# A change to a kernel

A Trainium2 kernel in raw Bass. Each change is traced through the code before it is run; then its result is given, and at the end why.

## The inputs

From the reference program:

~~~python
kernel_name = 'mk_audio_tower_d2_tok_audfeat512_r4_27d2d0'
~~~

The reference program's inputs, by name, type and shape:

~~~text
x: float32 [64, 375, 2]
L0_tok_W: float32 [256, 128]
L0_tok_b: float32 [128]
L0_tok_gamma: float32 [128]
L0_tok_beta: float32 [128]
L0_attn_proxy: float32 [16, 128]
L0_ffn_W_q: float32 [128, 1024]
L0_ffn_keys: float32 [8, 64, 2, 64]
L0_ffn_down_embed: float32 [16384, 128]
L0_ffn_up_embed: float32 [16384, 128]
L1_attn_We1: float32 [512, 128]
L1_attn_be1: float32 [512]
L1_attn_We2: float32 [128, 512]
L1_attn_be2: float32 [128]
L1_attn_Wk1: float32 [512, 128]
L1_attn_bk1: float32 [512]
L1_attn_Wk2: float32 [256, 512]
L1_attn_bk2: float32 [256]
L1_ffn_gate_w: float32 [128, 8]
L1_ffn_gate_b: float32 [8]
L1_ffn_w1: float32 [8, 128, 256]
L1_ffn_b1: float32 [8, 256]
L1_ffn_w2: float32 [8, 256, 128]
L1_ffn_b2: float32 [8, 128]
~~~

## The kernel

This version passes the check below. Parts that the changes do not touch are left out, as marked.

~~~python
from contextlib import ExitStack
import concourse.bass as bass
from concourse import mybir
F32 = mybir.dt.float32
ALU = mybir.AluOpType
ACT = mybir.ActivationFunctionType
AX = mybir.AxisListType
D = 128
CLIPS, PATCHES = 64, 4
BLOCK = 128
TILES = CLIPS * PATCHES // 128
PROXIES = 16
HEADS, KEYS, DKEY, TOPK = 8, 64, 64, 16
GROUPS, GHEADS = 2, 4
WEIGHED = ((0, 4), (4, 6), (6, 8))
HIDDEN = 512
CH = HIDDEN // 128
EXPERTS, FCH = 8, 2
NORMS = 5
TOK_EPS, LN_EPS = 1e-3, 1e-5
REMOVED = -3.4028234663852886e38
TAKEN = 3.0e38
RECTS = [(i, max(i, 1), TOPK // (i + 1)) for i in (0, 1, 2, 4, 8)]
PAIRS = sum(ni * nj for _, ni, nj in RECTS)
FIRST = dict(w=2 * D, tok_b=D)
CONST = dict(ident=128, gamma=D, beta=D, causal=128, proxy=PROXIES)
LATER = dict(clip=128, down=PAIRS, be1=CH, bk1=CH, bk2=2, b1=EXPERTS * FCH, gate=EXPERTS)
ROWS = dict(up=D, b2=D, be2=D, gate_b=EXPERTS)
MLPW = dict(we1=HIDDEN, wk1=HIDDEN, we2=CH * D, wk2=CH * 2 * D)
def columns(pack):
    at, out = 0, {}
# ... lines 32 to 35 left out
def build(nc, patches_in, first_in, const_in, later_in, rows_in, keyw_in, mlpw_in, w1_in, w2_in, out):
    with ExitStack() as ctx:
        def sb(name, shape):
            return ctx.enter_context(nc.sbuf_tensor(name, shape, F32))
        def bank(name):
            return ctx.enter_context(nc.psum_tensor(name, [128, 512], F32))
        def sem(name):
            return ctx.enter_context(nc.semaphore(name))
# ... lines 44 to 61 left out
        causal, proxy_t = const[:, CC["causal"]], const[:, CC["proxy"]]
# ... lines 63 to 70 left out
        keymat = sb("keymat", [128, HEADS, 2, KEYS])
        stats = sb("stats", [128, TILES, NORMS, 6])
# ... lines 73 to 78 left out
        xt = sb("xt", [128, TILES, 4, 128])
# ... lines 80 to 83 left out
        prods_t = sb("prods_t", [PROXIES, TILES, 128])
        mix_t = sb("mix_t", [PROXIES, TILES, 128])
        att_t = sb("att_t", [128, TILES, 128])
        scores = sb("scores", [128, TILES, HEADS, 2, KEYS])
# ... lines 88 to 116 left out
        hid = sb("hid", [128, TILES, EXPERTS, FCH, 128])
        acc = sb("acc", [128, TILES, EXPERTS + 1, D])
        busy = ctx.enter_context(nc.sbuf_tensor("busy", [128, 256], mybir.dt.bfloat16))
        chain = [bank(f"chain{t}") for t in range(TILES)]
        wide = [bank(f"wide{i}") for i in range(6)]
        patches_s = [sem(f"patches_in{t}") for t in range(TILES)]
        keyw_s = [sem(f"keyw_in{b}") for b in range(2)]
        first_in_s, const_s, later_s, rows_s, mlpw_s, w1_s, w2_s, stored = (
            sem(n) for n in ("first_in", "const_in", "later_in", "rows_in", "mlpw_in",
                             "w1_in", "w2_in", "stored"))
        consts_set, proxy_q_ready, busy_set = sem("consts_set"), sem("proxy_q_ready"), sem("busy_set")
        keymat_done, keymat_ready = sem("keymat_done"), sem("keymat_ready")
        stats_ready, var_ready, lnvar_ready, rstd_ready, h_ready, xn_ready, xt_done, xt_ready = (
            each(n) for n in ("stats_ready", "var_ready", "lnvar_ready", "rstd_ready", "h_ready",
                              "xn_ready", "xt_done", "xt_ready"))
# ... lines 132 to 156 left out
            "gate_left_ready", "gate_exp_ready", "gate_w_ready", "gate_sum", "gate_inv",
            "gate_t_done", "gate_t_ready", "b2_done", "hid_done", "expert_done",
            "gate_raw_ready", "b2_ready"))
        hid_ready = [sem(f"hid_ready{n}") for n in ("_even", "_odd")]
        acc_ready = each("acc_ready")
        score_bank = [[wide[0], wide[1]], [wide[2], wide[3]]]
        fold_bank = [wide[2], wide[3]]
        down_bank = wide[4]
        mlp_bank = [(wide[4], chain[t], wide[5]) for t in range(TILES)]
        hid_bank = [wide[0:2], wide[0:2] + wide[4:6]]
        expert_bank = wide[2:4]
        block = ctx.enter_context(nc.Block())
        @block.sync
        def _(sp):
# ... lines 171 to 207 left out
            def divide(t, n):
                hs = slice(*WEIGHED[n])
                pool.wait_ge(inv16_ready, len(WEIGHED) * t + n + 1)
                pool.tensor_tensor(
                    share[:, t, hs, :], chosen[:, t, hs, :],
                    inv16[:, t, hs].unsqueeze(2).to_broadcast([128, hs.stop - hs.start, PAIRS]),
                    ALU.mult).then_inc(share_ready[n], 1)
# ... lines 215 to 220 left out
        def _(pe):
            def stay_warm(n, bank=wide[5]):
                for _ in range(n):
                    nc.tensor.matmul(bank[:, 0:256], busy[:, 0:128], busy[:, :],
                                     start=True, stop=True)
# ... lines 226 to 244 left out
            def turn_x(t, n):
                pe.wait_ge(xn_ready[t], n + 1)
                nc.tensor.transpose(chain[t][:, 128:256], xn[:, t, n, :], ident)\
                    .then_inc(xt_done[t], 1)
            def proxy_products(t):
                pe.wait_ge(xt_ready[t], 1)
                if t == 0:
                    pe.wait_ge(proxy_q_ready, 1)
                nc.tensor.matmul(chain[t][:, 256:256 + PROXIES], xt[:, t, 0, :], proxy_q[:, :],
                                 start=True, stop=True)
                nc.tensor.matmul(chain[t][0:PROXIES, 384:512], proxy_t, xt[:, t, 0, :],
                                 start=True, stop=True).then_inc(prods_done, 1)
            def turn_mix(t):
                pe.wait_ge(mix_ready, t + 1)
                nc.tensor.transpose(chain[t][0:PROXIES, 0:128], mix[:, t, :], ident)\
                    .then_inc(mix_t_done, 1)
            def proxy_attention(t):
                pe.wait_ge(prods_t_ready, t + 1)
                pe.wait_ge(mix_t_ready, t + 1)
                nc.tensor.matmul(chain[t][:, 128:256], prods_t[:, t, :], mix_t[:, t, :],
                                 start=True, stop=True).then_inc(att_done, 1)
            def proxy_output(t):
                pe.wait_ge(att_ready, t + 1)
                nc.tensor.matmul(chain[t][:, 256:384], att_t[:, t, :], xn[:, t, 0, :],
                                 start=True, stop=True).then_inc(att_out, 1)
            def key_scores(t):
                pe.wait_ge(xt_ready[t], 2)
                for b in range(2):
                    if t == 0:
                        pe.wait_ge(keymat_ready, b + 1)
                    nc.tensor.matmul(
                        score_bank[t][b][:, :], xt[:, t, 1, :],
                        keymat[:, b * GHEADS:(b + 1) * GHEADS, :, :].rearrange("f h a k -> f (h a k)"),
                        start=True, stop=True).then_inc(scores_done, 1)
                if t == 0:
                    pe.wait_ge(later_s, 16)
                nc.tensor.matmul(down_bank[0:PAIRS, t * 128:(t + 1) * 128], later[:, LC["down"]],
                                 xt[:, t, 1, :], start=True, stop=True).then_inc(down_done, 1)
            def sum_heads(t, n):
                h0, h1 = WEIGHED[n]
# ... lines 285 to 290 left out
            def expert_up(t):
                pe.wait_ge(expert_t_ready, t + 1)
                if t == 0:
                    pe.wait_ge(rows_s, 16)
                nc.tensor.matmul(chain[t][:, 256:384], expert_t[:, t, :], rows[0:PAIRS, RC["up"]],
                                 start=True, stop=True).then_inc(up_done, 1)
# ... lines 297 to 329 left out
            def turn_clip(t):
                pe.wait_ge(clip_ready, t + 1)
                nc.tensor.transpose(chain[t][:, 128:256], clip_p[:, t, :], ident)\
                    .then_inc(clip_t_done, 1)
            def clip_output(t):
                pe.wait_ge(clip_t_ready, t + 1)
                pe.wait_ge(embs_ready, t + 1)
                nc.tensor.matmul(chain[t][:, 256:384], clip_t[:, t, :], embs[:, t, :],
                                 start=True, stop=True).then_inc(clip_out, 1)
            def gate_logits(t):
                pe.wait_ge(xt_ready[t], 4)
                nc.tensor.matmul(chain[t][:, 0:EXPERTS], ones[0:1, :], rows[0:1, RC["gate_b"]],
                                 start=True, stop=False)
                nc.tensor.matmul(chain[t][:, 0:EXPERTS], xt[:, t, 3, :], later[:, LC["gate"]],
                                 start=False, stop=True).then_inc(gate_done, 1)
            def expert_hidden(t, e):
                banks = hid_bank[t]
                if t == 0 and e == 0:
                    pe.wait_ge(w1_s, 16)
                if e >= len(banks):
                    pe.wait_ge(hid_ready[e % 2], EXPERTS // 2 * t + (e - len(banks)) // 2 + 1)
                for f in range(FCH):
                    last = nc.tensor.matmul(banks[e % len(banks)][:, f * 128:(f + 1) * 128],
                                            w1[:, e, f, :], xt[:, t, 3, :], start=True, stop=True)
                last.then_inc(hid_done, 1)
            def expert_output(t, e):
                if t == 0 and e == 0:
                    pe.wait_ge(w2_s, 16)
                if e >= 2:
                    pe.wait_ge(acc_ready[t], e - 1)
                elif t == 1:
                    pe.wait_ge(acc_ready[0], EXPERTS - 1 + e)
                pe.wait_ge(hid_ready[e % 2], EXPERTS // 2 * t + e // 2 + 1)
                for f in range(FCH):
                    last = nc.tensor.matmul(expert_bank[e % 2][:, 0:D], hid[:, t, e, f, :],
                                            w2[:, e, f, :], start=(f == 0), stop=(f == FCH - 1))
                last.then_inc(expert_done, 1)
            def turn_gate(t):
                pe.wait_ge(gate_w_ready, t + 1)
                nc.tensor.transpose(chain[t][0:EXPERTS, 0:128], gate_w[:, t, :], ident)\
                    .then_inc(gate_t_done, 1)
            def gate_bias(t):
                pe.wait_ge(gate_t_ready, t + 1)
                nc.tensor.matmul(chain[t][:, 384:512], gate_t[:, t, :], rows[0:EXPERTS, RC["b2"]],
                                 start=True, stop=True).then_inc(b2_done, 1)
            pe.wait_ge(busy_set, 1)
            stay_warm(14)
            project(0)
            stay_warm(2)
            project(1)
            stay_warm(8)
            pe.wait_ge(const_s, 16)
            fold_keys(0, 4)
            turn_x(0, 0)
            stay_warm(3)
            proxy_products(0)
            stay_warm(2)
            turn_x(1, 0)
            stay_warm(2)
            turn_mix(0)
            proxy_products(1)
            stay_warm(1)
            proxy_attention(0)
            stay_warm(5)
            proxy_output(0)
            turn_mix(1)
            fold_keys(4, 2)
            proxy_attention(1)
            fold_keys(6, 2)
            proxy_output(1)
            turn_x(0, 1)
            stay_warm(2)
            key_scores(0)
            turn_x(1, 1)
            stay_warm(2)
            key_scores(1)
            pe.wait_ge(gelu_ready, TILES)
            pe.wait_ge(left8_ready, 2)
            stay_warm(14, wide[3])
            sum_heads(0, 0)
            sum_heads(0, 1)
# ... lines 411 to 429 left out
            expert_hidden(0, 0)
            sum_heads(1, 0)
            expert_hidden(0, 1)
            expert_output(0, 0)
            sum_heads(1, 1)
            sum_heads(1, 2)
            expert_hidden(0, 2)
            expert_output(0, 1)
            expert_hidden(0, 3)
            expert_up(1)
            turn_gate(0)
            expert_output(0, 2)
            expert_hidden(0, 4)
            gate_bias(0)
            expert_output(0, 3)
            turn_x(1, 2)
            expert_hidden(0, 5)
            mlp_hidden(1)
            expert_output(0, 4)
            keys_queries(1)
            expert_hidden(0, 6)
            clip_logits(1)
            values(1)
            expert_output(0, 5)
            expert_hidden(0, 7)
            turn_clip(1)
            expert_output(0, 6)
            clip_output(1)
            expert_output(0, 7)
            stay_warm(10, wide[5])
            turn_x(1, 3)
            stay_warm(2, wide[5])
            gate_logits(1)
            for e in range(3):
                expert_hidden(1, e)
            for e in range(EXPERTS):
                if e + 3 < EXPERTS:
                    expert_hidden(1, e + 3)
                expert_output(1, e)
                if e == 1:
                    turn_gate(1)
                if e == 2:
                    gate_bias(1)
        @block.scalar
        def _(act):
            act.dma_start(patches[:, 0, :, :], patches_in[:, 0, :, :]).then_inc(patches_s[0], 16)
            act.dma_start(const[:, :], const_in).then_inc(const_s, 16)
            nc.scalar.preload_act_table_set("natural_log_exp_and_others")
            def inverse_std(t, n):
                act.wait_ge(var_ready[t], n + 1)
                e = 0 if n == 0 else 1
# ... lines 481 to 485 left out
            def keep_xt(t, n):
                act.wait_ge(xt_done[t], n + 1)
                nc.scalar.activation(xt[:, t, n, :], chain[t][:, 128:256], ACT.Copy)\
                    .then_inc(xt_ready[t], 1)
            def proxy_softmax(t):
                act.wait_ge(prod_max, t + 1)
                act.wait_ge(prods_t_ready, t + 1)
                nc.scalar.activation(mix[:, t, :], chain[t][:, 256:256 + PROXIES], ACT.Exp,
                                     bias=negmax[:, t, 0:1], accum_out=total[:, t, 0:1])\
                    .then_inc(mix_ready, 1)
            def keep_keymat(b):
                act.wait_ge(keymat_done, GHEADS * (b + 1))
                nc.scalar.activation(
                    keymat[:, b * GHEADS:(b + 1) * GHEADS, :, :].rearrange("f h a k -> f (h a k)"),
                    fold_bank[b][:, :], ACT.Copy).then_inc(keymat_ready, 1)
            def keep_scores(t, b):
                act.wait_ge(scores_done, 2 * t + b + 1)
                for q in range(2):
                    hs = b * GHEADS + 2 * q
                    nc.scalar.activation(
                        scores[:, t, hs:hs + 2, :, :].rearrange("p h a k -> p (h a k)"),
                        score_bank[t][b][:, q * 256:(q + 1) * 256], ACT.Copy)\
                        .then_inc(scores_ready, 1)
            def expert_gelu(t):
                act.wait_ge(down_done, TILES)
                nc.scalar.activation(gelu[:, t, :], down_bank[0:PAIRS, t * 128:(t + 1) * 128],
                                     ACT.Gelu).then_inc(gelu_ready, 1)
            def pair_exp(t, g):
                act.wait_ge(shifted_ready, GROUPS * t + g + 1)
                hs = slice(g * GHEADS, (g + 1) * GHEADS)
                nc.scalar.activation(expo[:, t, hs, :], shifted[:, t, hs, :], ACT.Exp)\
                    .then_inc(expo_ready, 1)
            def mlp_relu(t, i):
                to, bias = ((hk, bk1), (he, be1))[i // 2]
                act.wait_ge(mlp_done[i], t + 1)
                for c, u in enumerate(((0, 1), (2, 3), (0, 1, 2, 3))[i]):
                    nc.scalar.activation(to[:, t, u, :], mlp_bank[t][i][:, c * 128:(c + 1) * 128],
                                         ACT.Relu, bias=bias[:, u:u + 1]).then_inc(mlp_ready[i], 1)
            def keep_keys(t):
                act.wait_ge(key_done, t + 1)
                nc.scalar.activation(kq[:, t, 0, :], mlp_bank[t][0][:, 0:128], ACT.Identity,
                                     bias=bk2[:, 0:1]).then_inc(key_ready, 1)
            def keep_queries(t):
                act.wait_ge(query_done, t + 1)
                nc.scalar.activation(kq[:, t, 1, :], mlp_bank[t][1][:, 0:128], ACT.Identity,
                                     bias=bk2[:, 1:2]).then_inc(query_ready, 1)
            def keep_embs(t):
                act.wait_ge(embs_done, t + 1)
                nc.scalar.activation(embs[:, t, :], mlp_bank[t][2][:, 0:D], ACT.Copy)\
                    .then_inc(embs_ready, 1)
            def clip_softmax(t):
                act.wait_ge(logit_max, t + 1)
                nc.scalar.activation(clip_p[:, t, :], logits[:, t, :], ACT.Exp,
                                     bias=negmax[:, t, 1:2], accum_out=total[:, t, 1:2])\
                    .then_inc(clip_ready, 1)
            def keep_clip_t(t):
                act.wait_ge(clip_t_done, t + 1)
                nc.scalar.activation(clip_t[:, t, :], chain[t][:, 128:256], ACT.Copy)\
                    .then_inc(clip_t_ready, 1)
            def gate_softmax(t):
                act.wait_ge(gate_neg_ready, t + 1)
                nc.scalar.activation(gate_exp[:, t, :], gate[:, t, 0:EXPERTS], ACT.Exp,
                                     bias=gate_neg[:, t:t + 1]).then_inc(gate_exp_ready, 1)
            def keep_gate_t(t):
                act.wait_ge(gate_t_done, t + 1)
                nc.scalar.activation(gate_t[:, t, :], chain[t][0:EXPERTS, 0:128], ACT.Copy)\
                    .then_inc(gate_t_ready, 1)
            def expert_relu(t, e):
                act.wait_ge(hid_done, EXPERTS * t + e + 1)
                banks = hid_bank[t]
                for f in range(FCH):
                    unit = e * FCH + f
                    last = nc.scalar.activation(
                        hid[:, t, e, f, :], banks[e % len(banks)][:, f * 128:(f + 1) * 128],
                        ACT.Relu, bias=b1[:, unit:unit + 1])
                last.then_inc(hid_ready[0], 1)
            act.wait_ge(const_s, 16)
            nc.scalar.activation(proxy_q[:, :], proxy_t, ACT.Copy, scale=PROXIES ** -0.5)\
                .then_inc(proxy_q_ready, 1)
            act.wait_ge(consts_set, 3)
            inverse_std(0, 0)
            inverse_std(0, 1)
# ... lines 568 to 574 left out
            inverse_std(0, 2)
            keep_keymat(1)
            keep_xt(0, 1)
            keep_scores(0, 0)
            keep_scores(0, 1)
            inverse_std(1, 2)
            keep_xt(1, 1)
            keep_scores(1, 0)
            keep_scores(1, 1)
            for t in range(TILES):
                expert_gelu(t)
            nc.scalar.preload_act_table_set("natural_log_exp_and_others")
            act.wait_ge(later_s, 16)
            pair_exp(0, 0)
            pair_exp(0, 1)
            inverse_std(0, 3)
# ... lines 591 to 593 left out
            keep_keys(0)
            keep_queries(0)
            pair_exp(1, 0)
            clip_softmax(0)
            keep_embs(0)
            keep_clip_t(0)
            inverse_std(0, 4)
            pair_exp(1, 1)
            keep_xt(0, 3)
            gate_softmax(0)
            expert_relu(0, 0)
            expert_relu(0, 2)
            inverse_std(1, 3)
            keep_gate_t(0)
            expert_relu(0, 4)
            keep_xt(1, 2)
            mlp_relu(1, 0)
            mlp_relu(1, 2)
            keep_keys(1)
            keep_queries(1)
            expert_relu(0, 6)
            clip_softmax(1)
            keep_embs(1)
            keep_clip_t(1)
            inverse_std(1, 4)
            keep_xt(1, 3)
            expert_relu(1, 0)
            gate_softmax(1)
            expert_relu(1, 2)
            keep_gate_t(1)
            expert_relu(1, 4)
            expert_relu(1, 6)
        @block.vector
        def _(dve):
            dve.memset(busy[:, :], 1.0).then_inc(busy_set, 1)
            def moments(t, n, src):
                nc.vector.bn_stats(stats[:, t, n, :], src).then_inc(stats_ready[t], 1)
                dve.wait_ge(stats_ready[t], n + 1)
                nc.vector.bn_aggr(mv[:, t, n, :], stats[:, t, n, :]).then_inc(var_ready[t], 1)
            def normalize(t, n):
                dve.wait_ge(rstd_ready[t], n + 1)
                nc.vector.tensor_scalar(xn[:, t, n - 1, :], h[:, t, n - 1, :], mv[:, t, n, 0:1],
                                        rstd[:, t, n:n + 1], ALU.subtract, ALU.mult)\
                    .then_inc(xn_ready[t], 1)
# ... lines 638 to 647 left out
            def token_out(t):
                dve.wait_ge(centred_ready, t + 1)
                dve.wait_ge(rstd_ready[t], 1)
                nc.vector.scalar_tensor_tensor(h[:, t, 0, :], centred[:, t, :], rstd[:, t, 0:1],
                                               beta, ALU.mult, ALU.add).then_inc(h_ready[t], 1)
            def h_moments(t, n):
                dve.wait_ge(h_ready[t], n)
                moments(t, n, h[:, t, n - 1, :])
            def proxy_max(t):
                dve.wait_ge(prods_done, t + 1)
                nc.vector.tensor_reduce(negmax[:, t, 0:1], chain[t][:, 256:256 + PROXIES],
                                        axis=AX.X, op=ALU.max, negate=True).then_inc(prod_max, 1)
                nc.vector.tensor_copy(prods_t[:, t, :], chain[t][0:PROXIES, 384:512])\
                    .then_inc(prods_t_ready, 1)
            def keep_mix_t(t):
                dve.wait_ge(mix_t_done, t + 1)
# ... lines 664 to 676 left out
            def best_keys(t, hd):
# ... lines 678 to 681 left out
                for a in range(2):
                    dve.wait_ge(best8, 2 * HEADS * t + 2 * hd + a + 1)
                    nc.vector.match_replace(rest[:, t, hd, a, :], best[:, t, hd, a, 0:8],
                                            scores[:, t, hd, a, :], REMOVED).then_inc(rest_ready, 1)
                for a in range(2):
                    dve.wait_ge(rest_ready, 2 * HEADS * t + 2 * hd + a + 1)
                    nc.vector.max(best[:, t, hd, a, 8:16], rest[:, t, hd, a, :]).then_inc(best16, 1)
            def best_pairs(t, h0):
                two = (h0, h0 + 1)
                dve.wait_ge(pairs_ready, len(RECTS) * (GROUPS * t + h0 // GHEADS + 1))
                for hd in two:
                    nc.vector.max(pair_top[:, t, hd, 0:8], pairs[:, t, hd, :]).then_inc(pair8, 1)
                for hd in two:
                    dve.wait_ge(pair8, HEADS * t + hd + 1)
                    nc.vector.match_replace(left8[:, t, hd, :], pair_top[:, t, hd, 0:8],
                                            pairs[:, t, hd, :], REMOVED).then_inc(left8_ready, 1)
                for hd in two:
                    dve.wait_ge(left8_ready, HEADS * t + hd + 1)
                    nc.vector.max(pair_top[:, t, hd, 8:16], left8[:, t, hd, :]).then_inc(pair16, 1)
                for hd in two:
                    dve.wait_ge(pair16, HEADS * t + hd + 1)
                    nc.vector.match_replace(left16[:, t, hd, :], pair_top[:, t, hd, 8:16],
                                            left8[:, t, hd, :], REMOVED).then_inc(left16_ready, 1)
            def pair_weights(t, n):
                h0, h1 = WEIGHED[n]
                hs, at = slice(h0, h1), len(WEIGHED) * t + n + 1
                dve.wait_ge(left16_ready, HEADS * t + h1)
                dve.wait_ge(expo_ready, GROUPS * t + (h1 - 1) // GHEADS + 1)
                nc.vector.scalar_tensor_tensor(chosen[:, t, hs, :], left16[:, t, hs, :], REMOVED,
                                               expo[:, t, hs, :], ALU.is_equal, ALU.mult)\
                    .then_inc(chosen_ready, 1)
                dve.wait_ge(chosen_ready, at)
                nc.vector.tensor_reduce(norm16[:, t, hs], chosen[:, t, hs, :], axis=AX.X, op=ALU.add)\
                    .then_inc(norm16_ready, 1)
                dve.wait_ge(norm16_ready, at)
                nc.vector.reciprocal(inv16[:, t, hs], norm16[:, t, hs]).then_inc(inv16_ready, 1)
            def divide(t, n):
                hs = slice(*WEIGHED[n])
                dve.wait_ge(inv16_ready, len(WEIGHED) * t + n + 1)
                nc.vector.tensor_tensor(
                    share[:, t, hs, :], chosen[:, t, hs, :],
                    inv16[:, t, hs].unsqueeze(2).to_broadcast([128, hs.stop - hs.start, PAIRS]),
                    ALU.mult).then_inc(share_ready[n], 1)
            def expert_mix(t):
                dve.wait_ge(expert_w_done, t + 1)
                if t == 0:
                    dve.wait_ge(gelu_ready, TILES)
                nc.vector.tensor_tensor(expert_t[:, t, :], chain[t][0:PAIRS, 0:128], gelu[:, t, :],
                                        ALU.mult).then_inc(expert_t_ready, 1)
            def add_experts(t):
                dve.wait_ge(up_done, t + 1)
                nc.vector.tensor_tensor(h[:, t, 2, :], chain[t][:, 256:384], h[:, t, 1, :], ALU.add)\
                    .then_inc(h_ready[t], 1)
                h_moments(t, 3)
            def mlp_relu():
                dve.wait_ge(mlp_done[1], 2)
                for c, u in enumerate((2, 3)):
                    nc.vector.tensor_scalar(hk[:, 1, u, :], mlp_bank[1][1][:, c * 128:(c + 1) * 128],
                                            bk1[:, u:u + 1], 0.0, ALU.add, ALU.max)\
                        .then_inc(mlp_ready[1], 1)
            def clip_max(t):
                dve.wait_ge(logits_done, t + 1)
                nc.vector.tensor_tensor(logits[:, t, :], chain[t][:, 0:128], other_clip, ALU.add)\
                    .then_inc(logits_ready, 1)
                dve.wait_ge(logits_ready, t + 1)
                nc.vector.tensor_reduce(negmax[:, t, 1:2], logits[:, t, :], axis=AX.X, op=ALU.max,
                                        negate=True).then_inc(logit_max, 1)
            def add_clip(t):
                dve.wait_ge(clip_ready, t + 1)
                nc.vector.reciprocal(inv[:, t, 1:2], total[:, t, 1:2]).then_inc(clip_inv, 1)
                dve.wait_ge(clip_out, t + 1)
                dve.wait_ge(clip_inv, t + 1)
                nc.vector.scalar_tensor_tensor(h[:, t, 3, :], chain[t][:, 256:384], inv[:, t, 1:2],
                                               h[:, t, 2, :], ALU.mult, ALU.add)\
                    .then_inc(h_ready[t], 1)
                h_moments(t, 4)
            def gate_sort(t):
                dve.wait_ge(gate_done, t + 1)
                nc.vector.tensor_copy(gate[:, t, 0:EXPERTS], chain[t][:, 0:EXPERTS])\
# ... lines 761 to 784 left out
            def expert_relu(t, e):
# ... lines 786 to 789 left out
                    last = nc.vector.tensor_scalar(
                        hid[:, t, e, f, :], banks[e % len(banks)][:, f * 128:(f + 1) * 128],
                        b1[:, unit:unit + 1], 0.0, ALU.add, ALU.max)
                last.then_inc(hid_ready[1], 1)
            def add_expert(t, e):
                dve.wait_ge(expert_done, EXPERTS * t + e + 1)
                before = acc[:, t, e, :]
# ... lines 797 to 801 left out
                    before = acc[:, t, 0, :]
                else:
                    dve.wait_ge(acc_ready[t], e)
                nc.vector.scalar_tensor_tensor(acc[:, t, e + 1, :], expert_bank[e % 2][:, 0:D],
                                               gate_w[:, t, e:e + 1], before, ALU.mult, ALU.add)\
                    .then_inc(acc_ready[t], 1)
            def add_biases(t):
                dve.wait_ge(b2_done, t + 1)
                dve.wait_ge(acc_ready[t], 5)
                nc.vector.tensor_tensor(acc[:, t, 0, :], chain[t][:, 384:512], acc[:, t, 5, :],
                                        ALU.add).then_inc(b2_ready, 1)
# ... lines 813 to 839 left out
            best_pairs(0, 2)
            pair_weights(0, 0)
            best_pairs(0, 4)
            pair_weights(0, 1)
            best_pairs(0, 6)
            pair_weights(0, 2)
            divide(0, 2)
            best_keys(1, 0)
            expert_mix(0)
            best_keys(1, 1)
            add_experts(0)
            best_keys(1, 2)
            normalize(0, 3)
            for hd in range(3, HEADS):
                best_keys(1, hd)
            best_pairs(1, 0)
            clip_max(0)
            best_pairs(1, 2)
            pair_weights(1, 0)
            best_pairs(1, 4)
            add_clip(0)
            best_pairs(1, 6)
            normalize(0, 4)
            pair_weights(1, 1)
            pair_weights(1, 2)
            divide(1, 2)
            gate_sort(0)
            gate_weights(0)
            expert_relu(0, 1)
            add_expert(0, 0)
            expert_mix(1)
            add_expert(0, 1)
            add_experts(1)
            expert_relu(0, 3)
            normalize(1, 3)
            add_expert(0, 2)
            add_expert(0, 3)
            expert_relu(0, 5)
            mlp_relu()
            add_expert(0, 4)
            add_biases(0)
            clip_max(1)
            add_expert(0, 5)
            expert_relu(0, 7)
            add_expert(0, 6)
            add_clip(1)
            add_expert(0, 7)
            normalize(1, 4)
            gate_sort(1)
            expert_relu(1, 1)
            gate_weights(1)
            expert_relu(1, 3)
            for e in range(EXPERTS):
                if e == 5:
                    add_biases(1)
                add_expert(1, e)
                if e in (0, 2):
                    expert_relu(1, e + 5)
def kernel(**inputs):
    import numpy as np
    import concourse.bacc as bacc
# ... lines 901 to 952 left out
    args = [nc.dram_tensor(f"{n}_dram", v.shape, mybir.dt.from_np(v.dtype), kind="ExternalInput").ap()
            for n, v in arrays.items()]
    out = nc.dram_tensor("out_dram", (CLIPS, PATCHES, D), F32, kind="ExternalOutput").ap()
# ... lines 956 to 959 left out
~~~

## The check

Each version is built for the chip and then run in the instruction-level simulator with its race detector on. The run must end, and the outputs must be finite and agree with the reference within bounds. A version can fail by a data race, a semaphore race, a deadlock, NaN or inf, wrong values, a read of memory that it has not written, or a refusal by the build. The simulator fills memory that was never written with NaN and refuses most reads of bytes that still belong to an earlier tile.

## Change 1, to the kernel above

~~~diff
--- before.py
+++ after.py
@@ -157,14 +157,15 @@
             "gate_left_ready", "gate_exp_ready", "gate_w_ready", "gate_sum", "gate_inv",
             "gate_t_done", "gate_t_ready", "b2_done", "hid_done", "expert_done",
             "gate_raw_ready", "b2_ready"))
-        hid_ready = [sem(f"hid_ready{n}") for n in ("_even", "_odd")]
+        hid_ready, odd_ready = sem("hid_ready"), sem("odd_ready")
         acc_ready = each("acc_ready")
-        score_bank = [[wide[0], wide[1]], [wide[2], wide[3]]]
+        score_bank = [(wide[0], wide[1], wide[4], wide[5]), (wide[2], wide[3], wide[0], wide[1])]
         fold_bank = [wide[2], wide[3]]
         down_bank = wide[4]
+        prods_bank = (wide[4], chain[1])
         mlp_bank = [(wide[4], chain[t], wide[5]) for t in range(TILES)]
-        hid_bank = [wide[0:2], wide[0:2] + wide[4:6]]
-        expert_bank = wide[2:4]
+        hid_bank = [wide[0:2], (wide[0], wide[1], wide[4])]
+        expert_bank = [wide[2:4], (wide[2], wide[3], wide[5], chain[0])]
         block = ctx.enter_context(nc.Block())
         @block.sync
         def _(sp):
@@ -252,7 +253,7 @@
                     pe.wait_ge(proxy_q_ready, 1)
                 nc.tensor.matmul(chain[t][:, 256:256 + PROXIES], xt[:, t, 0, :], proxy_q[:, :],
                                  start=True, stop=True)
-                nc.tensor.matmul(chain[t][0:PROXIES, 384:512], proxy_t, xt[:, t, 0, :],
+                nc.tensor.matmul(prods_bank[t][0:PROXIES, 384:512], proxy_t, xt[:, t, 0, :],
                                  start=True, stop=True).then_inc(prods_done, 1)
             def turn_mix(t):
                 pe.wait_ge(mix_ready, t + 1)
@@ -269,15 +270,20 @@
                                  start=True, stop=True).then_inc(att_out, 1)
             def key_scores(t):
                 pe.wait_ge(xt_ready[t], 2)
-                for b in range(2):
-                    if t == 0:
-                        pe.wait_ge(keymat_ready, b + 1)
+                for q in range(HEADS // 2):
+                    if t == 0 and q % 2 == 0:
+                        pe.wait_ge(keymat_ready, q // 2 + 1)
+                    elif t == 1 and q >= 2:
+                        pe.wait_ge(scores_ready, q - 1)
                     nc.tensor.matmul(
-                        score_bank[t][b][:, :], xt[:, t, 1, :],
-                        keymat[:, b * GHEADS:(b + 1) * GHEADS, :, :].rearrange("f h a k -> f (h a k)"),
+                        score_bank[t][q][:, 0:4 * KEYS], xt[:, t, 1, :],
+                        keymat[:, 2 * q:2 * q + 2, :, :].rearrange("f h a k -> f (h a k)"),
                         start=True, stop=True).then_inc(scores_done, 1)
+            def down(t):
                 if t == 0:
                     pe.wait_ge(later_s, 16)
+                    pe.wait_ge(scores_ready, 3)
+                pe.wait_ge(xt_ready[t], 2)
                 nc.tensor.matmul(down_bank[0:PAIRS, t * 128:(t + 1) * 128], later[:, LC["down"]],
                                  xt[:, t, 1, :], start=True, stop=True).then_inc(down_done, 1)
             def sum_heads(t, n):
@@ -342,26 +348,32 @@
                                  start=True, stop=False)
                 nc.tensor.matmul(chain[t][:, 0:EXPERTS], xt[:, t, 3, :], later[:, LC["gate"]],
                                  start=False, stop=True).then_inc(gate_done, 1)
+            def hidden_wait(t, e):
+                if t == 1:
+                    pe.wait_ge(hid_ready, EXPERTS // 2 + e + 1)
+                else:
+                    pe.wait_ge((hid_ready, odd_ready)[e % 2], e // 2 + 1)
             def expert_hidden(t, e):
                 banks = hid_bank[t]
                 if t == 0 and e == 0:
                     pe.wait_ge(w1_s, 16)
                 if e >= len(banks):
-                    pe.wait_ge(hid_ready[e % 2], EXPERTS // 2 * t + (e - len(banks)) // 2 + 1)
+                    hidden_wait(t, e - len(banks))
                 for f in range(FCH):
                     last = nc.tensor.matmul(banks[e % len(banks)][:, f * 128:(f + 1) * 128],
                                             w1[:, e, f, :], xt[:, t, 3, :], start=True, stop=True)
                 last.then_inc(hid_done, 1)
             def expert_output(t, e):
+                banks = expert_bank[t]
                 if t == 0 and e == 0:
                     pe.wait_ge(w2_s, 16)
-                if e >= 2:
-                    pe.wait_ge(acc_ready[t], e - 1)
+                if e >= len(banks):
+                    pe.wait_ge(acc_ready[t], e - len(banks) + 1)
                 elif t == 1:
-                    pe.wait_ge(acc_ready[0], EXPERTS - 1 + e)
-                pe.wait_ge(hid_ready[e % 2], EXPERTS // 2 * t + e // 2 + 1)
+                    pe.wait_ge(acc_ready[0], min(EXPERTS, EXPERTS - 1 + e))
+                hidden_wait(t, e)
                 for f in range(FCH):
-                    last = nc.tensor.matmul(expert_bank[e % 2][:, 0:D], hid[:, t, e, f, :],
+                    last = nc.tensor.matmul(banks[e % len(banks)][:, 0:D], hid[:, t, e, f, :],
                                             w2[:, e, f, :], start=(f == 0), stop=(f == FCH - 1))
                 last.then_inc(expert_done, 1)
             def turn_gate(t):
@@ -373,38 +385,39 @@
                 nc.tensor.matmul(chain[t][:, 384:512], gate_t[:, t, :], rows[0:EXPERTS, RC["b2"]],
                                  start=True, stop=True).then_inc(b2_done, 1)
             pe.wait_ge(busy_set, 1)
-            stay_warm(14)
+            stay_warm(11)
             project(0)
             stay_warm(2)
             project(1)
             stay_warm(8)
             pe.wait_ge(const_s, 16)
-            fold_keys(0, 4)
+            fold_keys(0, 3)
             turn_x(0, 0)
-            stay_warm(3)
+            fold_keys(3, 1)
             proxy_products(0)
-            stay_warm(2)
+            stay_warm(6)
+            turn_mix(0)
             turn_x(1, 0)
             stay_warm(2)
-            turn_mix(0)
+            proxy_attention(0)
             proxy_products(1)
+            fold_keys(4, 2)
             stay_warm(1)
-            proxy_attention(0)
-            stay_warm(5)
             proxy_output(0)
+            fold_keys(6, 2)
             turn_mix(1)
-            fold_keys(4, 2)
+            stay_warm(2)
             proxy_attention(1)
-            fold_keys(6, 2)
+            stay_warm(4)
+            turn_x(0, 1)
             proxy_output(1)
-            turn_x(0, 1)
-            stay_warm(2)
             key_scores(0)
             turn_x(1, 1)
-            stay_warm(2)
+            down(0)
+            down(1)
             key_scores(1)
-            pe.wait_ge(gelu_ready, TILES)
-            pe.wait_ge(left8_ready, 2)
+            pe.wait_ge(scores_ready, HEADS // 2 * TILES)
+            pe.wait_ge(left8_ready, 4)
             stay_warm(14, wide[3])
             sum_heads(0, 0)
             sum_heads(0, 1)
@@ -430,46 +443,46 @@
             expert_hidden(0, 0)
             sum_heads(1, 0)
             expert_hidden(0, 1)
-            expert_output(0, 0)
             sum_heads(1, 1)
             sum_heads(1, 2)
+            expert_output(0, 0)
+            expert_up(1)
             expert_hidden(0, 2)
             expert_output(0, 1)
             expert_hidden(0, 3)
-            expert_up(1)
             turn_gate(0)
+            turn_x(1, 2)
             expert_output(0, 2)
+            mlp_hidden(1)
+            gate_bias(0)
             expert_hidden(0, 4)
-            gate_bias(0)
+            keys_queries(1)
             expert_output(0, 3)
-            turn_x(1, 2)
             expert_hidden(0, 5)
-            mlp_hidden(1)
-            expert_output(0, 4)
-            keys_queries(1)
-            expert_hidden(0, 6)
             clip_logits(1)
             values(1)
+            expert_output(0, 4)
+            turn_clip(1)
+            expert_hidden(0, 6)
+            clip_output(1)
             expert_output(0, 5)
             expert_hidden(0, 7)
-            turn_clip(1)
             expert_output(0, 6)
-            clip_output(1)
+            stay_warm(3, wide[5])
             expert_output(0, 7)
-            stay_warm(10, wide[5])
             turn_x(1, 3)
             stay_warm(2, wide[5])
             gate_logits(1)
-            for e in range(3):
+            for e in range(2):
                 expert_hidden(1, e)
             for e in range(EXPERTS):
-                if e + 3 < EXPERTS:
-                    expert_hidden(1, e + 3)
+                if e + 2 < EXPERTS:
+                    expert_hidden(1, e + 2)
+                if e == 2:
+                    turn_gate(1)
+                if e == 4:
+                    gate_bias(1)
                 expert_output(1, e)
-                if e == 1:
-                    turn_gate(1)
-                if e == 2:
-                    gate_bias(1)
         @block.scalar
         def _(act):
             act.dma_start(patches[:, 0, :, :], patches_in[:, 0, :, :]).then_inc(patches_s[0], 16)
@@ -489,7 +502,8 @@
                     .then_inc(xt_ready[t], 1)
             def proxy_softmax(t):
                 act.wait_ge(prod_max, t + 1)
-                act.wait_ge(prods_t_ready, t + 1)
+                if t == 1:
+                    act.wait_ge(prods_t_ready, 2)
                 nc.scalar.activation(mix[:, t, :], chain[t][:, 256:256 + PROXIES], ACT.Exp,
                                      bias=negmax[:, t, 0:1], accum_out=total[:, t, 0:1])\
                     .then_inc(mix_ready, 1)
@@ -498,14 +512,11 @@
                 nc.scalar.activation(
                     keymat[:, b * GHEADS:(b + 1) * GHEADS, :, :].rearrange("f h a k -> f (h a k)"),
                     fold_bank[b][:, :], ACT.Copy).then_inc(keymat_ready, 1)
-            def keep_scores(t, b):
-                act.wait_ge(scores_done, 2 * t + b + 1)
-                for q in range(2):
-                    hs = b * GHEADS + 2 * q
-                    nc.scalar.activation(
-                        scores[:, t, hs:hs + 2, :, :].rearrange("p h a k -> p (h a k)"),
-                        score_bank[t][b][:, q * 256:(q + 1) * 256], ACT.Copy)\
-                        .then_inc(scores_ready, 1)
+            def keep_scores(t, q):
+                act.wait_ge(scores_done, HEADS // 2 * t + q + 1)
+                nc.scalar.activation(
+                    scores[:, t, 2 * q:2 * q + 2, :, :].rearrange("p h a k -> p (h a k)"),
+                    score_bank[t][q][:, 0:4 * KEYS], ACT.Copy).then_inc(scores_ready, 1)
             def expert_gelu(t):
                 act.wait_ge(down_done, TILES)
                 nc.scalar.activation(gelu[:, t, :], down_bank[0:PAIRS, t * 128:(t + 1) * 128],
@@ -558,7 +569,7 @@
                     last = nc.scalar.activation(
                         hid[:, t, e, f, :], banks[e % len(banks)][:, f * 128:(f + 1) * 128],
                         ACT.Relu, bias=b1[:, unit:unit + 1])
-                last.then_inc(hid_ready[0], 1)
+                last.then_inc(hid_ready, 1)
             act.wait_ge(const_s, 16)
             nc.scalar.activation(proxy_q[:, :], proxy_t, ACT.Copy, scale=PROXIES ** -0.5)\
                 .then_inc(proxy_q_ready, 1)
@@ -575,16 +586,15 @@
             inverse_std(0, 2)
             keep_keymat(1)
             keep_xt(0, 1)
-            keep_scores(0, 0)
-            keep_scores(0, 1)
+            for q in range(HEADS // 2):
+                keep_scores(0, q)
             inverse_std(1, 2)
             keep_xt(1, 1)
-            keep_scores(1, 0)
-            keep_scores(1, 1)
             for t in range(TILES):
                 expert_gelu(t)
             nc.scalar.preload_act_table_set("natural_log_exp_and_others")
-            act.wait_ge(later_s, 16)
+            for q in range(HEADS // 2):
+                keep_scores(1, q)
             pair_exp(0, 0)
             pair_exp(0, 1)
             inverse_std(0, 3)
@@ -594,40 +604,46 @@
             keep_keys(0)
             keep_queries(0)
             pair_exp(1, 0)
+            pair_exp(1, 1)
             clip_softmax(0)
             keep_embs(0)
             keep_clip_t(0)
             inverse_std(0, 4)
-            pair_exp(1, 1)
             keep_xt(0, 3)
+            expert_relu(0, 0)
             gate_softmax(0)
-            expert_relu(0, 0)
+            inverse_std(1, 3)
             expert_relu(0, 2)
-            inverse_std(1, 3)
             keep_gate_t(0)
-            expert_relu(0, 4)
             keep_xt(1, 2)
             mlp_relu(1, 0)
+            expert_relu(0, 4)
             mlp_relu(1, 2)
             keep_keys(1)
             keep_queries(1)
-            expert_relu(0, 6)
             clip_softmax(1)
             keep_embs(1)
             keep_clip_t(1)
+            expert_relu(0, 6)
             inverse_std(1, 4)
             keep_xt(1, 3)
             expert_relu(1, 0)
             gate_softmax(1)
+            expert_relu(1, 1)
             expert_relu(1, 2)
             keep_gate_t(1)
-            expert_relu(1, 4)
-            expert_relu(1, 6)
+            for e in range(3, EXPERTS):
+                expert_relu(1, e)
         @block.vector
         def _(dve):
             dve.memset(busy[:, :], 1.0).then_inc(busy_set, 1)
             def moments(t, n, src):
                 nc.vector.bn_stats(stats[:, t, n, :], src).then_inc(stats_ready[t], 1)
+                variance(t, n)
+            def h_stats(t, n):
+                dve.wait_ge(h_ready[t], n)
+                nc.vector.bn_stats(stats[:, t, n, :], h[:, t, n - 1, :]).then_inc(stats_ready[t], 1)
+            def variance(t, n):
                 dve.wait_ge(stats_ready[t], n + 1)
                 nc.vector.bn_aggr(mv[:, t, n, :], stats[:, t, n, :]).then_inc(var_ready[t], 1)
             def normalize(t, n):
@@ -651,13 +667,13 @@
                 nc.vector.scalar_tensor_tensor(h[:, t, 0, :], centred[:, t, :], rstd[:, t, 0:1],
                                                beta, ALU.mult, ALU.add).then_inc(h_ready[t], 1)
             def h_moments(t, n):
-                dve.wait_ge(h_ready[t], n)
-                moments(t, n, h[:, t, n - 1, :])
+                h_stats(t, n)
+                variance(t, n)
             def proxy_max(t):
                 dve.wait_ge(prods_done, t + 1)
                 nc.vector.tensor_reduce(negmax[:, t, 0:1], chain[t][:, 256:256 + PROXIES],
                                         axis=AX.X, op=ALU.max, negate=True).then_inc(prod_max, 1)
-                nc.vector.tensor_copy(prods_t[:, t, :], chain[t][0:PROXIES, 384:512])\
+                nc.vector.tensor_copy(prods_t[:, t, :], prods_bank[t][0:PROXIES, 384:512])\
                     .then_inc(prods_t_ready, 1)
             def keep_mix_t(t):
                 dve.wait_ge(mix_t_done, t + 1)
@@ -686,7 +702,7 @@
                 for a in range(2):
                     dve.wait_ge(rest_ready, 2 * HEADS * t + 2 * hd + a + 1)
                     nc.vector.max(best[:, t, hd, a, 8:16], rest[:, t, hd, a, :]).then_inc(best16, 1)
-            def best_pairs(t, h0):
+            def first_pairs(t, h0):
                 two = (h0, h0 + 1)
                 dve.wait_ge(pairs_ready, len(RECTS) * (GROUPS * t + h0 // GHEADS + 1))
                 for hd in two:
@@ -695,6 +711,8 @@
                     dve.wait_ge(pair8, HEADS * t + hd + 1)
                     nc.vector.match_replace(left8[:, t, hd, :], pair_top[:, t, hd, 0:8],
                                             pairs[:, t, hd, :], REMOVED).then_inc(left8_ready, 1)
+            def last_pairs(t, h0):
+                two = (h0, h0 + 1)
                 for hd in two:
                     dve.wait_ge(left8_ready, HEADS * t + hd + 1)
                     nc.vector.max(pair_top[:, t, hd, 8:16], left8[:, t, hd, :]).then_inc(pair16, 1)
@@ -702,18 +720,25 @@
                     dve.wait_ge(pair16, HEADS * t + hd + 1)
                     nc.vector.match_replace(left16[:, t, hd, :], pair_top[:, t, hd, 8:16],
                                             left8[:, t, hd, :], REMOVED).then_inc(left16_ready, 1)
+            def best_pairs(t, h0):
+                first_pairs(t, h0)
+                last_pairs(t, h0)
             def pair_weights(t, n):
                 h0, h1 = WEIGHED[n]
-                hs, at = slice(h0, h1), len(WEIGHED) * t + n + 1
+                hs = slice(h0, h1)
                 dve.wait_ge(left16_ready, HEADS * t + h1)
                 dve.wait_ge(expo_ready, GROUPS * t + (h1 - 1) // GHEADS + 1)
                 nc.vector.scalar_tensor_tensor(chosen[:, t, hs, :], left16[:, t, hs, :], REMOVED,
                                                expo[:, t, hs, :], ALU.is_equal, ALU.mult)\
                     .then_inc(chosen_ready, 1)
-                dve.wait_ge(chosen_ready, at)
+            def weight_sum(t, n):
+                hs = slice(*WEIGHED[n])
+                dve.wait_ge(chosen_ready, len(WEIGHED) * t + n + 1)
                 nc.vector.tensor_reduce(norm16[:, t, hs], chosen[:, t, hs, :], axis=AX.X, op=ALU.add)\
                     .then_inc(norm16_ready, 1)
-                dve.wait_ge(norm16_ready, at)
+            def weight_inverse(t, n):
+                hs = slice(*WEIGHED[n])
+                dve.wait_ge(norm16_ready, len(WEIGHED) * t + n + 1)
                 nc.vector.reciprocal(inv16[:, t, hs], norm16[:, t, hs]).then_inc(inv16_ready, 1)
             def divide(t, n):
                 hs = slice(*WEIGHED[n])
@@ -732,7 +757,6 @@
                 dve.wait_ge(up_done, t + 1)
                 nc.vector.tensor_tensor(h[:, t, 2, :], chain[t][:, 256:384], h[:, t, 1, :], ALU.add)\
                     .then_inc(h_ready[t], 1)
-                h_moments(t, 3)
             def mlp_relu():
                 dve.wait_ge(mlp_done[1], 2)
                 for c, u in enumerate((2, 3)):
@@ -746,15 +770,15 @@
                 dve.wait_ge(logits_ready, t + 1)
                 nc.vector.tensor_reduce(negmax[:, t, 1:2], logits[:, t, :], axis=AX.X, op=ALU.max,
                                         negate=True).then_inc(logit_max, 1)
-            def add_clip(t):
+            def clip_inverse(t):
                 dve.wait_ge(clip_ready, t + 1)
                 nc.vector.reciprocal(inv[:, t, 1:2], total[:, t, 1:2]).then_inc(clip_inv, 1)
+            def add_clip(t):
                 dve.wait_ge(clip_out, t + 1)
                 dve.wait_ge(clip_inv, t + 1)
                 nc.vector.scalar_tensor_tensor(h[:, t, 3, :], chain[t][:, 256:384], inv[:, t, 1:2],
                                                h[:, t, 2, :], ALU.mult, ALU.add)\
                     .then_inc(h_ready[t], 1)
-                h_moments(t, 4)
             def gate_sort(t):
                 dve.wait_ge(gate_done, t + 1)
                 nc.vector.tensor_copy(gate[:, t, 0:EXPERTS], chain[t][:, 0:EXPERTS])\
@@ -790,7 +814,7 @@
                     last = nc.vector.tensor_scalar(
                         hid[:, t, e, f, :], banks[e % len(banks)][:, f * 128:(f + 1) * 128],
                         b1[:, unit:unit + 1], 0.0, ALU.add, ALU.max)
-                last.then_inc(hid_ready[1], 1)
+                last.then_inc(odd_ready, 1)
             def add_expert(t, e):
                 dve.wait_ge(expert_done, EXPERTS * t + e + 1)
                 before = acc[:, t, e, :]
@@ -802,7 +826,7 @@
                     before = acc[:, t, 0, :]
                 else:
                     dve.wait_ge(acc_ready[t], e)
-                nc.vector.scalar_tensor_tensor(acc[:, t, e + 1, :], expert_bank[e % 2][:, 0:D],
+                nc.vector.scalar_tensor_tensor(acc[:, t, e + 1, :], expert_bank[t][e % len(expert_bank[t])][:, 0:D],
                                                gate_w[:, t, e:e + 1], before, ALU.mult, ALU.add)\
                     .then_inc(acc_ready[t], 1)
             def add_biases(t):
@@ -840,61 +864,79 @@
             best_pairs(0, 2)
             pair_weights(0, 0)
             best_pairs(0, 4)
+            weight_sum(0, 0)
             pair_weights(0, 1)
-            best_pairs(0, 6)
+            weight_inverse(0, 0)
+            first_pairs(0, 6)
+            weight_sum(0, 1)
+            last_pairs(0, 6)
+            weight_inverse(0, 1)
             pair_weights(0, 2)
+            weight_sum(0, 2)
+            weight_inverse(0, 2)
             divide(0, 2)
             best_keys(1, 0)
             expert_mix(0)
             best_keys(1, 1)
             add_experts(0)
             best_keys(1, 2)
+            h_moments(0, 3)
+            best_keys(1, 3)
             normalize(0, 3)
-            for hd in range(3, HEADS):
+            for hd in range(4, HEADS):
                 best_keys(1, hd)
             best_pairs(1, 0)
             clip_max(0)
             best_pairs(1, 2)
             pair_weights(1, 0)
+            clip_inverse(0)
             best_pairs(1, 4)
+            weight_sum(1, 0)
             add_clip(0)
-            best_pairs(1, 6)
+            pair_weights(1, 1)
+            h_stats(0, 4)
+            weight_inverse(1, 0)
+            variance(0, 4)
+            first_pairs(1, 6)
+            weight_sum(1, 1)
             normalize(0, 4)
-            pair_weights(1, 1)
+            last_pairs(1, 6)
+            weight_inverse(1, 1)
             pair_weights(1, 2)
+            weight_sum(1, 2)
+            weight_inverse(1, 2)
             divide(1, 2)
             gate_sort(0)
+            expert_mix(1)
             gate_weights(0)
+            add_experts(1)
+            h_moments(1, 3)
             expert_relu(0, 1)
             add_expert(0, 0)
-            expert_mix(1)
+            normalize(1, 3)
+            expert_relu(0, 3)
             add_expert(0, 1)
-            add_experts(1)
-            expert_relu(0, 3)
-            normalize(1, 3)
             add_expert(0, 2)
+            mlp_relu()
             add_expert(0, 3)
             expert_relu(0, 5)
-            mlp_relu()
             add_expert(0, 4)
             add_biases(0)
             clip_max(1)
             add_expert(0, 5)
             expert_relu(0, 7)
             add_expert(0, 6)
+            clip_inverse(1)
             add_clip(1)
+            h_moments(1, 4)
             add_expert(0, 7)
             normalize(1, 4)
             gate_sort(1)
-            expert_relu(1, 1)
             gate_weights(1)
-            expert_relu(1, 3)
             for e in range(EXPERTS):
                 if e == 5:
                     add_biases(1)
                 add_expert(1, e)
-                if e in (0, 2):
-                    expert_relu(1, e + 5)
 def kernel(**inputs):
     import numpy as np
     import concourse.bacc as bacc
~~~

### Trace

1. Hunks in order.
 - Semaphores: the `hid_ready` pair becomes `hid_ready` (ScalarE) and `odd_ready` (VectorE). Bank lists: `score_bank` gets four per tile, `prods_bank` is new, `hid_bank[1]` is wide0/1/4, `expert_bank` is per tile.
 - PE bodies: `proxy_products` uses `prods_bank`; `key_scores` has four 256-column pieces; `down` is split off; `hidden_wait` is added; `expert_output` has a deeper rotation.
 - PE order: proxy phase, scores, expert phase and the last loop.
 - ScalarE: `proxy_softmax` wait only at t=1, `keep_scores(t, q)`, `later_s` wait removed, reordered calls, all `expert_relu(1, e)`.
 - VectorE: `moments`, `best_pairs`, `pair_weights`, `add_clip` split up; calls reordered; odd relus of tile 1 removed.

2. `prods_bank[0]` is wide4. Can ScalarE read chain0 beside VectorE now that `prods_t_ready` is dropped at t=0? `proxy_max(0)` reads chain0 only in the reduce, and `act.wait_ge(prod_max, t + 1)` follows it. The copy reads wide4, so no bank is shared. At t=1 both are in chain1 and `act.wait_ge(prods_t_ready, 2)` remains. `turn_mix(1)` needs `mix_ready` 2, so the VectorE copy is also finished. This matters because the Trainium skill (PSUM) counts even two reads of one bank as a collision.

3. `score_bank`, t=0: wide0, 1, 4, 5. Is wide4 free at q=2? Its earlier reader is the `prods_t` copy, and `proxy_attention(0)` waited for `prods_t_ready` 1. wide5 held only warm-up output on PE. keymat: q=0 waits 1, q=2 waits 2, and `2 * q:2 * q + 2` covers heads 0-1, 2-3, 4-5, 6-7. 2·2·64 = 256 columns match `0:4 * KEYS`.

4. `score_bank`, t=1: wide2, 3, 0, 1. wide2/3 held folded keys, read before `keymat_ready` 2, already waited. q=2 waits `scores_ready` 1 (wide0 read) and q=3 waits 2 (wide1 read). `keep_scores(1, q)` waits 4+q+1 = 5..8 and PE makes 8 increments. The old form also gave four `scores_ready` per tile in the same head order, so VectorE's counts hold.

5. `down(0)` writes wide4 after `scores_ready` 3, so q=2 has been read. `down(1)` waits `xt_ready[1]` 2. Both gelus wait `down_done` 2. Does a cycle form? PE: scores(0), `turn_x(1, 1)`, down, down, scores(1). ScalarE: keep_scores(0), `inverse_std(1, 2)`, `keep_xt(1, 1)`, gelus, keep_scores(1). Each need lies earlier on the other queue.

6. Removed `gelu_ready` wait on PE: who protects wide4 before `mlp_hidden(0)`? `scores_ready` 8 comes from ScalarE instructions behind the gelus (strict FIFO). Separately, `expert_mix(0)` waits `gelu_ready`, and `expert_up` waits `expert_t_ready`. `scores_ready` 8 also frees wide3 for the 14 warm-ups, wide0/1 for hidden and wide5. `left8_ready` 4 is reached by the pairs of heads 0-3.

7. Removed `act.wait_ge(later_s, 16)`: ScalarE next uses bk1, be1, b1 as biases. `expert_gelu` waits `down_done`, and PE raised it after `pe.wait_ge(later_s, 16)`. Ordered transitively.

8. Tile 0 hidden counts: ScalarE relus 0, 2, 4, 6 give `hid_ready` 1..4; VectorE relus 1, 3, 5, 7 give `odd_ready` 1..4. `hidden_wait(0, 5)` is `odd_ready` 3: correct. Tile 1: ScalarE alone in order 0..7 gives 5..12, and `EXPERTS // 2 + e + 1` is 5, 9, 12 for e=0, 4, 7. One producer per semaphore, so no mixed increments.

9. `hid_bank[1]`: e=0, 1 reuse wide0/1, whose relus 6 and 7 were waited in `expert_output(0, 6)` and `(0, 7)`. e=2 takes wide4, read last by `keep_keys(1)`, before `keep_clip_t(1)` on ScalarE, and `clip_output(1)` waits that. e=3 waits 5, e=7 waits 9 (relu 4, same bank wide1). Closed.

10. `expert_bank[1]`: e=0 waits `acc_ready[0]` 7 (wide2 last used by expert 6), e=1 waits 8 (wide3, expert 7). e=2 wide5: `embs` was read before `clip_output(1)`. e=3 is chain0: readers are `keep_gate_t(0)`, waited by `gate_bias(0)`, and `add_biases(0)`, which precedes `add_expert(0, 7)` on VectorE and is covered by 8. e=4 waits `acc_ready[1]` 1, e=7 waits 4. VectorE reads `expert_bank[t][e % len(expert_bank[t])]`, the same bank.

11. Tile-0 expert phase for cycles. `inverse_std(1, 3)` now precedes `expert_relu(0, 2)`; it needs `h_moments(1, 3)`, which needs `expert_up(1)`. PE reaches that after `expert_output(0, 0)`, needing only relu(0,0), earlier on ScalarE. VectorE reaches `h_moments` after `gate_weights(0)`, whose `gate_softmax(0)` is also earlier. `turn_x(1, 2)` needs `normalize(1, 3)`, placed after `add_expert(0, 0)`, already fed. `keys_queries(1)` needs VectorE `mlp_relu`, behind `add_expert(0, 2)`: `expert_output(0, 2)` precedes `mlp_hidden(1)` on PE. ScalarE's relu(0,4) needs `expert_hidden(0, 4)`, issued before `keys_queries(1)`.

12. Further: `clip_max(1)` sits behind `add_expert(0, 4)`; `expert_output(0, 4)` is before `turn_clip(1)`. `keep_clip_t(1)` precedes relu(0,6), whose matmul comes between `turn_clip` and `clip_output`. `expert_output(0, 7)` needs `acc_ready[0]` 6 and `odd_ready` 4, both ahead of `add_clip(1)`. No cycle.

13. Last loop: `turn_gate(1)` comes at e=2, after hidden(1,4), which needs `hid_ready` 6 (relu 1). ScalarE has relu 0, gate_softmax, relu 1, relu 2, then `keep_gate_t(1)`, so turn_gate is reachable. `gate_bias(1)` at e=4 needs that copy, and `add_biases(1)` then needs five accumulations, with outputs 0..4 issued. Fine.

14. VectorE splits: chosen, norm16 and inv16 are raised in order (0,0), (0,1), (0,2), (1,0), (1,1), (1,2), agreeing with 3t+n+1. `pair_weights(1, 1)` needs `left16_ready` 14 and `expo_ready` 4; `pair_exp(1, 1)` is now before `clip_softmax(0)`, so it does not wait for `inverse_std(0, 4)`. The removed `h_moments(…, 3)` and `(…, 4)` calls reappear once per tile, (0, 4) as `h_stats(0, 4)` and `variance(0, 4)`; `clip_inverse` precedes each `add_clip`.

15. Proxy phase reorder: `turn_mix(0)` now precedes `turn_x(1, 0)`, `proxy_attention(0)` precedes `proxy_products(1)`, and `turn_x(0, 1)` precedes `proxy_output(1)`. Would ScalarE put `keep_xt(1, 0)` before `proxy_softmax(0)`, or VectorE `proxy_max(1)` before `keep_mix_t(0)`? Those call lists are left out and not guessed; nothing printed makes a cycle. The `fold_keys` total is still 3+1+2+2 = 8, in head order.

16. All new banks and counts close. The riskiest new access is `expert_output(1, 3)` into chain0, closed by `min(EXPERTS, EXPERTS - 1 + e)`, which requires `acc_ready[0]` 8. The remaining doubt is a deadlock in the unprinted proxy order of step 15. The forecast is a pass.

Verdict before the run: it passes the check (chance of passing: 83 in 100).

### Result

The version passed the check.

## Why change 1 passed

A near version failed with a data race:

~~~text
PsumBankConflict: PSUM bank conflict (core 0): PE WRITE(wide3) and the earlier Activation READ(wide3) both use PSUM bank 5, partitions 0-31, and nothing orders them: the earlier instruction is Activation instruction #31 and engine PE is only synchronized with Activation instructions through #29.
Prior Instruction I-578 : ACT Activation wait:S[scores_done]>=6 out=[dt.float32@scores_set+1280:[[2048, 128], [1, 256]]] in=[dt.float32@wide3_set:[[512, 128], [1, 256]], 0, 1, 0] func=ActivationFunctionType.Copy  update:S[scores_ready]++1
[cut]
~~~

From that version to this one:

~~~diff
--- before.py
+++ after.py
@@ -417,5 +417,5 @@
             down(1)
             key_scores(1)
-            pe.wait_ge(gelu_ready, TILES)
+            pe.wait_ge(scores_ready, HEADS // 2 * TILES)
             pe.wait_ge(left8_ready, 4)
             stay_warm(14, wide[3])
~~~

The place where the near version broke is `stay_warm(14, wide[3])`, the first PE write to that bank after the wait that differs. `score_bank[1][1]` is `wide[3]`, and `keep_scores(1, 1)` reads it on ScalarE. This change moves the tile-1 score copies behind both `expert_gelu` calls, so `gelu_ready` no longer covers them. In the starting kernel all score copies preceded the gelus, so that wait did.

The line that holds is `pe.wait_ge(scores_ready, HEADS // 2 * TILES)`. The count is 4 · 2 = 8, reached only after `keep_scores(1, 3)`, with one increment per copy on one strictly FIFO engine.

The near version kept `pe.wait_ge(gelu_ready, TILES)`. Its message names a PE write and an Activation read of `wide3`, the reader waiting `scores_done` at 6: 4 · 1 + 1 + 1, which is `keep_scores(1, 1)`. PE was synchronized through #29, likely the second gelu, and the reader is #31. `left8_ready` at 4 does not help, since it counts tile 0's pairs. `key_scores(1)` itself waits `scores_ready` only to 2.

The deciding rule is in the message and the PSUM page: two engines must not touch one bank and quadrant unordered. The starting kernel's safety by the old wait is read from the code.

On a chip. No chip run of this version is shown, and a pass in the simulator leaves that open.

The trace in hindsight. The forecast was right. Step 6 decided it: it gave `scores_ready` 8 as what "also frees wide3 for the 14 warm-ups", the protection the near version lacked. Step 16 ranked chain0 in `expert_output(1, 3)` as riskiest instead; the passing run raised no fault there, and no failing run shown isolates it.

One claim is false. Step 11 says PE reaches `expert_up(1)` after `expert_output(0, 0)`, "needing only relu(0,0)"; that call also has `pe.wait_ge(w2_s, 16)`. The no-cycle finding stands.

Step 15 left the unprinted proxy-phase order open as a possible deadlock; the pass settles that in the simulator. Steps 6 and 11 also lean on `mlp_hidden` and `keys_queries`, whose bodies are left out.

To carry over. When copies out of a PSUM bank move behind other work on their engine, check that some wait ahead of the bank's next write counts an event at or after the last moved copy out of that bank, not one that used to follow it.
